# A change to a kernel

A Trainium2 kernel in raw Bass. Each change is traced through the code before it is run; then its result is given, and at the end why.

## The inputs

From the reference program:

~~~python
kernel_name = 'mk_prb_d1_jaxref_r4_27c7b6'
~~~

The reference program's inputs, by name, type and shape:

~~~text
L0_attn_x: float32 [4, 1024, 256]
L0_attn_W: float32 [512, 256]
L0_ffn_Wq: float32 [256, 256]
L0_ffn_Wk_c: float32 [256, 64]
L0_ffn_Wv_c: float32 [256, 64]
L0_ffn_Wk: float32 [64, 256]
L0_ffn_Wv: float32 [64, 256]
L0_ffn_Wo: float32 [256, 256]
L0_ffn_W_shared_in: float32 [256, 1024]
L0_ffn_W_shared_out: float32 [512, 256]
L0_ffn_W1_shared: float32 [256, 1024]
L0_ffn_W2_experts: float32 [8, 512, 256]
L0_ffn_Wg_gate: float32 [256, 2]
L0_ffn_We_gate: float32 [256, 8]
L0_ffn_group_bias: float32 [2]
L0_ffn_expert_bias: float32 [8]
L0_ffn_norm1_w: float32 [256]
L0_ffn_norm2_w: float32 [256]
~~~

## The kernel

This version passes the check below. Parts that the changes do not touch are left out, as marked.

~~~python
import concourse.bass as bass
from concourse import mybir
from contextlib import ExitStack, contextmanager
import itertools
import math
F32 = mybir.dt.float32
BF16 = mybir.dt.bfloat16
F32R = mybir.dt.float32r
ACT = mybir.ActivationFunctionType
ALU = mybir.AluOpType
AX = mybir.AxisListType
P = 128
B, S, D = 4, 1024, 256
N = B * S
CH = 512
NCH = N // CH
TPC = CH // P
# ... lines 18 to 22 left out
HID, E = 512, 8
EPG = 4
KH = HID // P
GATES = 2 + E
CLASSES = 2 * (EPG * (EPG - 1) // 2)
TILES = N // P + CLASSES - 1
TABLE = TILES + 1
BASE, REST, SHARES = HID, HID + D, HID + 2 * D
# ... lines 31 to 36 left out
PASSES = ((HI, HI), (HI, LO), (LO, HI))
# ... lines 38 to 57 left out
        self.sp, self.passed = sp, passed
    def ge(self, sem, value):
        self.sp.wait_ge(sem, value)
        self.sp.sem_inc(self.passed, 1)
# ... lines 62 to 69 left out
        base = -(-nc.sbuf_base // 32) * 32
        self.base, self.all = base, ctx.enter_context(nc.sbuf_tensor("h_place", [P, 2 * self.AHEAD * PAIRS * S], F32))
        assert nc.sbuf_base == base + 2 * self.AHEAD * self.PLACE
        at = lambda name, i, dt: nc.alloc_sbuf_tensor_at(name, [P, PAIRS, S], dt, offset=base + i * self.PLACE)
# ... lines 74 to 104 left out
    def load_values(self, eng, n, signal):
        t0, h0 = (n // NG) * S, (n % NG) * GH
        eng.dma_start(self.values[:, :, :, :].rearrange("p j h d -> p j (h d)"),
                      self.dram[2][t0:t0 + S, h0 * DH:(h0 + GH) * DH]
                      .rearrange("(j p) c -> p j c", p=P)).then_inc(signal, 16)
    def places(self, r):
        return self.vh[r][:, :, :, 0:DH]
class Turning:
    LINKS = 5
    STORES = 4
    def __init__(self, nc, ctx, sem, heads, q_d, k_d):
        sb = lambda name, shape, dt=F32: ctx.enter_context(nc.sbuf_tensor(name, shape, dt))
        sems = lambda name: [sem(f"{name}{s}") for s in range(2)]
# ... lines 118 to 132 left out
        for half in range(2):
# ... lines 134 to 159 left out
def project(nc, sem, x, w_kv_t, w_q, w_kc, w_vc, w_k, w_v, rope_cos, rope_sin,
            xn_d, xnT_d, kaT_d, va_d, vh_d, causal, turning):
    with ExitStack() as ctx:
        sb = lambda name, shape, dt=F32: ctx.enter_context(nc.sbuf_tensor(name, shape, dt))
        sems = lambda name: [sem(f"{name}{s}") for s in range(2)]
# ... lines 165 to 196 left out
        made = [sems(f"p_made{j}") for j in range(7)]
# ... lines 198 to 460 left out
class CausalInputs:
# ... lines 462 to 471 left out
    def constants(self, pool):
# ... lines 473 to 478 left out
        gp.affine_select(out=self.mask[:, :], in_=self.mask[:, :], compare_op=ALU.is_ge, fill=MASKED,
                         base=0, pattern=[[-1, P]], channel_multiplier=1).then_inc(self.const_set, 1)
    def add_set(self, nc, ctx):
        s = len(self.sets)
        sb = lambda name, shape: ctx.enter_context(nc.sbuf_tensor(f"{name}{s}", shape, F32))
# ... lines 484 to 493 left out
def causal_attention(nc, sem, inputs, ya_d, heads, turning):
    with ExitStack() as ctx:
        sb = lambda name, shape, dt=F32: ctx.enter_context(nc.sbuf_tensor(name, shape, dt))
        sems = lambda name: [sem(f"{name}{s}") for s in range(2)]
# ... lines 498 to 542 left out
        with nc.Block() as block:
# ... lines 544 to 568 left out
            def _(sp):
                wait = Waits(sp, passed)
# ... lines 571 to 723 left out
class FeedForwardWeights:
    def __init__(self, nc, ctx, w_o, ws_in, ws_out, w1, w2, w_g, w_e, b_g, b_e, n1_w, n2_w):
        sb = lambda name, shape, dt=F32: ctx.enter_context(nc.sbuf_tensor(name, shape, dt))
# ... lines 727 to 733 left out
        self.shared = [sb(f"w_shared{part}", [P, KD, 2 * HID], F32R) for part in (HI, LO)]
        self.shared_out = [sb(f"w_shared_out{part}", [P, KH, D], F32R) for part in (HI, LO)]
        fan = lambda v: v.rearrange("(o n) -> o n", o=1).broadcast_to([P, v.shape[0]])
        part = lambda w: w.rearrange("(k p) m -> p k m", p=P)
# ... lines 738 to 741 left out
        self.pieces = [(part(w2[e]), [w[:, e, :, :] for w in self.experts]) for e in range(E)]
# ... lines 743 to 745 left out
class Chunk:
    def __init__(self, nc, ctx, ot_d, xn_d, rt_d):
        sb = lambda name, shape: ctx.enter_context(nc.sbuf_tensor(name, shape, F32))
# ... lines 749 to 755 left out
    def load_values(self, eng, c, signal):
        for m in range(KD):
            for g in range(2):
                src = self.dram[0][(c // 2) * NG + 2 * m + g, :, bass.ds((c % 2) * CH, CH)]\
                    .rearrange("(h w) t -> h w t", w=VW)
                at = slice(g * P // 2, (g + 1) * P // 2)
                eng.dma_start(self.val[at, m, :], src[:, 0:DH, :]).then_inc(signal, 16)
# ... lines 763 to 774 left out
class Fills:
    def __init__(self, buffers, made, free, keys):
        self.buffers, self.made, self.free = buffers, made, free
        self.n = {key: n for n, key in enumerate(keys)}
    def buffer(self, key):
        return self.buffers[self.n[key] % len(self.buffers)]
    def free_of(self, key):
        return self.free[self.n[key] % len(self.buffers)]
    def emptied(self, key):
        return self.free_of(key), self.n[key] // len(self.buffers)
    def filled(self, key):
        return self.made, self.n[key] + 1
    def released(self, key):
        return self.free_of(key), self.n[key] // len(self.buffers) + 1
class Room:
    def __init__(self, whole, start, end):
        self.whole, self.used, self.end = whole, start, end
    def take(self, *shape):
        n = math.prod(shape)
        at, self.used = self.used, self.used + n
# ... lines 795 to 800 left out
class Routing:
    SA = KD
    SENDS = TPC * 16
# ... lines 804 to 808 left out
    def __init__(self, nc, ctx, heads, ffw, chunk, idx_d):
        sem = ctx.enter_context(stage_semaphores(nc))
        sb = lambda name, shape, dt: ctx.enter_context(nc.sbuf_tensor(name, shape, dt))
        I32 = mybir.dt.int32
        self.nc, self.ffw, self.chunk, self.idx_d = nc, ffw, chunk, idx_d
        whole = HeadInputs.AHEAD * PAIRS * S
# ... lines 815 to 820 left out
        self.gt, self.ge = (large.take(TPC * 2, EPG, EPG) for s in range(2))
        self.listed_rows = large.take(P)
        self.ident, self.earlier, self.ones = (small.take(P) for i in range(3))
        self.before = small.take(1, EPG * EPG)
        self.starts, self.run = (small.take(CLASSES) for i in range(2))
        self.tokens = small.take(N // P)
# ... lines 827 to 840 left out
        self.terms = [other.take(TPC * 2, self.HALF) for i in range(2)]
# ... lines 842 to 863 left out
        self.sent = [sem(f"r_sent{s}") for s in range(2)]
# ... lines 865 to 869 left out
    def constants(self, pool):
# ... lines 871 to 890 left out
        gp.affine_select(out=ident, in_=ident, compare_op=ALU.not_equal, fill=1.0,
                         base=0, pattern=[[-1, P]], channel_multiplier=1).then_inc(done, 1)
        for square, n in ((self.before, EPG), (self.lower, CLASSES)):
            each = square[:, 0, :].rearrange("p (e j) -> p e j", j=n)
            gp.affine_select(out=each, in_=each, compare_op=ALU.is_gt, fill=0.0,
                             base=0, pattern=[[1, n], [-1, n]], channel_multiplier=0).then_inc(done, 1)
        gp.affine_select(out=earlier, in_=earlier, compare_op=ALU.is_gt, fill=0.0,
                         base=0, pattern=[[1, P]], channel_multiplier=-1).then_inc(done, 1)
# ... lines 899 to 905 left out
    def send(self, pool, c):
        if c == 0:
            pool.wait_ge(self.cleared, 16)
        pool.wait_ge(self.placed, c + 1)
        places = self.idx_d.rearrange("a t -> (a t)").rearrange("(n o) -> n o", o=1)
        for j in range(TPC):
            pool.indirect_dma_start(places, bass.IndirectOffsetOnAxis(self.sent_to[c % 2][:, j:j + 1], 0),
                                    self.tokens[:, c * TPC + j:c * TPC + j + 1], None).then_inc(self.sent[c % 2], 16)
    def gather_lists(self, pool):
        pool.wait_ge(self.located, 1)
        for s in range(2):
            pool.wait_ge(self.sent[s], NCH // 2 * self.SENDS)
        pool.indirect_dma_start(self.listed_rows[0:TABLE, :], None, self.idx_d,
                                bass.IndirectOffsetOnAxis(self.table[0:TABLE, 0:1], 0)).then_inc(self.rows_in, 16)
    def out_projection(self, pe, c, fills, tiles):
        key = ("WO", c)
# ... lines 922 to 932 left out
        key = ("XT", c)
# ... lines 934 to 941 left out
        key = ("GATE", c)
# ... lines 943 to 950 left out
    def rank_tokens(self, pe, c, fills):
        key = ("RANK", c)
        n = (TPC + 1) * CLASSES
        flat = lambda a: a.rearrange("p j c -> p (j c)")
        ps = fills.buffer(key)
        pe.wait_ge(self.flagged, c + 1)
        pe.wait_ge(*fills.emptied(key))
        self.nc.tensor.matmul(ps[:, 0, 0:n], self.earlier, flat(self.flags), start=True, stop=False)
        self.nc.tensor.matmul(ps[:, 0, 0:n], self.ones, flat(self.sums), start=False, stop=True)\
            .then_inc(fills.made, 1)
    def turn_lists(self, pe, fills):
        key = ("LISTS", 0)
        pe.wait_ge(self.rows_in, 16)
        pe.wait_ge(*fills.emptied(key))
        self.nc.tensor.transpose(fills.buffer(key)[:, 0, 0:TABLE], self.listed_rows[0:TABLE, :],
                                 self.ident[0:TABLE, 0:TABLE]).then_inc(fills.made, 1)
# ... lines 967 to 991 left out
        key = ("WO", c)
# ... lines 993 to 1004 left out
    def normalise(self, dve, c, to):
        x1 = self.x1
        dve.wait_ge(self.sd_done, c + 1)
        self.link(dve, self.nc.vector.reciprocal(self.rstd, self.sd))
        for j in range(TPC):
            ins = self.nc.vector.scalar_tensor_tensor(to[:, j, :], x1[:, j, :], self.rstd[:, j:j + 1],
                                                      self.ffw.n1[:, :], ALU.mult, ALU.mult)
        ins.then_inc(self.x1_done, 1)
    def take_turned(self, dve, c, fills):
        key = ("XT", c)
# ... lines 1015 to 1019 left out
        key, v = ("GATE", c), self.nc.vector
# ... lines 1021 to 1031 left out
    def classify(self, dve, c):
        v, ex, gsel, gp, pe, gt, ge = self.nc.vector, self.ex, self.gsel, self.gp, self.pe, self.gt, self.ge
# ... lines 1034 to 1060 left out
        for at, one, others in self.pairings():
# ... lines 1062 to 1073 left out
        at = 0
# ... lines 1075 to 1078 left out
    def weigh(self, dve, c):
        v, pe, by_group = self.nc.vector, self.pe, self.by_group(self.flags)
        lows, highs = self.terms
        for at, one, others in self.pairings():
            v.tensor_tensor(lows[:, :, at], by_group[:, :, at],
                            pe[:, :, one].broadcast_to([P, TPC * 2, others.stop - others.start]), ALU.mult)
            ins = v.tensor_tensor(highs[:, :, at], by_group[:, :, at], pe[:, :, others], ALU.mult)
        self.link(dve, ins)
        for i, terms in enumerate(self.terms):
            ins = v.tensor_reduce(self.shares[c % 2][:, :, i], terms.rearrange("p a c -> p (a c)")
                                  .rearrange("p (t c) -> p t c", t=TPC), AX.X, ALU.add)
        self.link(dve, ins)
    def place(self, dve, c, fills):
        key, v, ranks, run = ("RANK", c), self.nc.vector, self.ranks, self.run
        mine = self.ranks[:, 0:TPC, :]
        dve.wait_ge(*fills.filled(key))
        v.tensor_copy(ranks.rearrange("p t c -> p (t c)"), fills.buffer(key)[:, 0, 0:(TPC + 1) * CLASSES])\
            .then_inc(fills.free_of(key), 1)
        dve.wait_ge(*fills.released(key))
        self.link(dve, v.tensor_tensor(mine, mine, run.unsqueeze(1).broadcast_to([P, TPC, CLASSES]), ALU.add))
        self.link(dve, v.tensor_tensor(mine, mine, self.flags[:, 0:TPC, :], ALU.mult))
        self.link(dve, v.tensor_reduce(self.spot, mine, AX.X, ALU.add))
        if c >= 2:
            dve.wait_ge(self.sent[c % 2], c // 2 * self.SENDS)
        v.tensor_copy(self.sent_to[c % 2][:, :], self.spot).then_inc(self.placed, 1)
        self.link(dve, v.tensor_tensor(run, run, ranks[:, TPC, :], ALU.add))
# ... lines 1105 to 1107 left out
    def locate(self, dve):
        v, number = self.nc.vector, self.tokens[:, 0:1]
        parts = self.scratch()[0][:, 0:CLASSES * (N // P)].rearrange("p (c k) -> p c k", c=CLASSES)
        below = self.scratch()[1][:, 0:CLASSES * CLASSES].rearrange("p (c k) -> p c k", c=CLASSES)
        self.link(dve, v.tensor_tensor(self.count, self.run, self.starts, ALU.subtract))
        self.link(dve, v.tensor_tensor(parts, self.count.unsqueeze(2).broadcast_to([P, CLASSES, N // P]),
                                       self.steps.broadcast_to([P, CLASSES, N // P]), ALU.is_gt))
        self.link(dve, v.tensor_reduce(self.tiles, parts, AX.X, ALU.add))
        self.link(dve, v.tensor_tensor(below, self.tiles.unsqueeze(1).broadcast_to([P, CLASSES, CLASSES]),
                                       self.lower[:, 0, :].rearrange("p (c k) -> p c k", c=CLASSES), ALU.mult))
        self.link(dve, v.tensor_reduce(self.begin, below, AX.X, ALU.add))
        self.link(dve, v.tensor_scalar(self.under, self.begin, number, None, ALU.is_le))
        self.link(dve, v.tensor_reduce(self.before_it, self.under, AX.X, ALU.add))
        self.link(dve, v.tensor_tensor(self.under, self.under, self.begin, ALU.mult))
        self.link(dve, v.tensor_reduce(self.last_begin, self.under, AX.X, ALU.max))
        self.link(dve, v.scalar_tensor_tensor(self.row, self.before_it, float(N // P), number, ALU.mult, ALU.add))
        self.link(dve, v.scalar_tensor_tensor(self.row, self.row, -float(N // P), self.last_begin,
                                              ALU.add, ALU.subtract))
        v.tensor_scalar(self.table[:, :], self.row, float(self.EMPTY), None, ALU.min).then_inc(self.located, 1)
    def pick(self, dve):
        v = self.nc.vector
        many = [P, TABLE, CLASSES]
        under, terms = (a[:, 0:TABLE * CLASSES].rearrange("p (t c) -> p t c", t=TABLE) for a in self.scratch())
        both = self.scratch()[1][:, TABLE * CLASSES:TABLE * CLASSES + 2 * TABLE].rearrange("p (i t) -> p i t", i=2)
        self.link(dve, v.tensor_tensor(under, self.begin.unsqueeze(1).broadcast_to(many),
                                       self.number.broadcast_to(many), ALU.is_le))
        for i in range(2):
            self.link(dve, v.tensor_tensor(terms, under, self.rise[i].broadcast_to(many), ALU.mult))
            self.link(dve, v.tensor_reduce(both[:, i, :], terms, AX.X, ALU.add))
        v.tensor_copy(self.picks[:, :, :], both).then_inc(self.picked, 1)
    def take_lists(self, dve, fills, signal):
        key = ("LISTS", 0)
        dve.wait_ge(*fills.filled(key))
        self.nc.vector.tensor_copy(self.listed[:, :], fills.buffer(key)[:, 0, 0:TABLE]).then_inc(fills.free_of(key), 1)
def head_attention(nc, inputs, ot_d, ffw, chunk, routing):
    with ExitStack() as ctx:
        sb = lambda name, shape, dt=F32: ctx.enter_context(nc.sbuf_tensor(name, shape, dt))
        sem = ctx.enter_context(stage_semaphores(nc))
        sems = lambda name, n: [sem(f"{name}{i}") for i in range(n)]
        RING = HeadInputs.RING
        AHEAD = HeadInputs.AHEAD
        LOADS = HeadInputs.LOADS
        STEPS = B * NG
        NQ = S // CH
# ... lines 1152 to 1161 left out
        TILES = GH * QT
# ... lines 1163 to 1169 left out
        negm = room.take(TILES)
        mparts = sb("h_mparts", [TILES, SHIFT, P], F32R)
        sk = [ctx.enter_context(nc.psum_tensor(f"h_sk{i}", [P, CH], F32)) for i in range(BANKS)]
        sq = [ctx.enter_context(nc.psum_tensor(f"h_sq{i}", [P, SIDES, CH], F32)) for i in range(2)]
# ... lines 1174 to 1176 left out
        latest, before = {}, []
# ... lines 1178 to 1209 left out
        ROOT_AT, TURN_AT, GATES_AT, EXP_AT, COUNT_AT = 8, 10, 11, 14, 15
# ... lines 1211 to 1213 left out
        with nc.Block() as block:
            @block.gpsimd
            def _(pool):
# ... lines 1217 to 1220 left out
                nc.gpsimd.affine_select(out=ident, in_=ident, compare_op=ALU.not_equal, fill=1.0,
                                        base=0, pattern=[[-1, P]], channel_multiplier=1).then_inc(const_set, 1)
# ... lines 1223 to 1233 left out
                for n, (src, (hi, lo)) in enumerate(ffw.pieces):
                    whole = piece.rearrange("p (k m) -> p k m", m=D) if len(src.shape) == 3 else piece
                    pool.wait_ge(rests_done, n)
                    pool.dma_start(whole, src).then_inc(piece_in, 16)
                    pool.wait_ge(piece_in, n * 16 + 16)
                    nc.gpsimd.tensor_copy(hi, whole).then_inc(rounded, 1)
                    pool.wait_ge(rounded, n + 1)
                    nc.gpsimd.tensor_tensor(lo, whole, hi.bitcast(F32), ALU.subtract).then_inc(rests_done, 1)
                    if n % 6 == 1 and next_step < RING + 1:
                        spread_values(next_step)
                        next_step += 1
                for n in range(next_step, STEPS):
                    spread_values(n)
# ... lines 1247 to 1254 stand in the diff
            def _(sp):
                wait = Waits(sp, passed)
                def load(n):
                    r = n % RING
                    if n >= RING:
                        wait.ge(pv_done, (n - RING + 1) * UNITS)
                    else:
                        wait.ge(ones_set, SIDES)
                    inputs.load(sp, n, loaded[r])
                    if n > AHEAD:
                        wait.ge(spread, n - AHEAD)
                    inputs.load_values(sp, n, values_in)
                def shift(n):
                    r, slot = n % RING, turn_slot(n)
                    wait.ge(sq_free[slot % 2], slot // 2 + 1)
# ... lines 1270 to 1277 left out
                for n in range(STEPS):
                    if n == STEPS - 2:
                        for c in range(NQ):
                            sp.wait_ge(stored[c], (n - 1) * 16)
                        sp.wait_ge(rests_done, len(ffw.pieces))
                        chunk.load_sums(sp, 0, routing.inverse[:, 0, :], routing.sums_in[0])
                        chunk.load_values(sp, 0, routing.values_in)
# ... lines 1285 to 1290 left out
                sp.wait_ge(routing.sa_done, Routing.SA)
# ... lines 1292 to 1294 left out
            def _(pe):
                def item(n, m):
                    p, i, half = m // (QT * NQ), m // NQ % QT, m % NQ
# ... lines 1298 to 1306 left out
                def turn_maxima(n):
# ... lines 1308 to 1310 left out
                    nc.tensor.transpose(sq[slot % 2][0:TILES, 0, 0:P], negm, ident).then_inc(sq_made, 1)
                def score(n, w, p):
# ... lines 1313 to 1316 left out
                    emptied = [before[f + g] for g in range(SIDES) if before[f + g] is not None]
# ... lines 1318 to 1408 left out
            def _(dve):
# ... lines 1410 to 1420 left out
                def round_maxima(n):
# ... lines 1422 to 1425 left out
                    nc.vector.tensor_copy(mparts[:, HI, :], sq[slot % 2][0:TILES, 0, 0:P]).then_inc(m_rounded, 1)
# ... lines 1427 to 1445 left out
                routing.normalise(dve, 0, routing.x1)
# ... lines 1447 to 1449 left out
                routing.weigh(dve, 0)
                routing.place(dve, 0, first)
                routing.head(dve, 1)
def feed_forward(nc, inputs, heads, ya_d, ffw, routing, rows_d, hidden_d, out):
    with ExitStack() as ctx:
        sb = lambda name, shape, dt=F32: ctx.enter_context(nc.sbuf_tensor(name, shape, dt))
        sem = ctx.enter_context(stage_semaphores(nc))
        sems = lambda name, n=2: [sem(f"{name}{s}") for s in range(n)]
        n2 = ffw.n2
        w2s = ffw.experts
        wso = ffw.shared_out
# ... lines 1461 to 1464 left out
        whole = [routing.large.take(CH) for s in range(2)]
        x1p = [sb(f"f_x1p{part}", [P, KD, CH], F32R) for part in (HI, LO)]
        h = [sb(f"f_h{part}", [P, KH, CH], F32R) for part in (HI, LO)]
        rows = [Room(heads.all, 0, TPC * ROW).take(TPC, ROW), sb("f_rows", [P, TPC, ROW])]
        flat = lambda a: a.rearrange("p a b -> p (a b)")
        early = [flat(a)[:, i * HID:(i + 1) * HID] for a in (x1T, x1) for i in range(2)]
        EARLY = len(early)
        SLOTS = 2 * TPC
        slot = lambda t: rows[t % SLOTS // TPC][:, t % TPC, :]
        base = lambda t: slot(t)[:, BASE:BASE + D]
        normal = lambda c: rows[c % 2][:, :, BASE:BASE + D]
        KEPT = 4
# ... lines 1477 to 1483 stand in the diff
        hidden_stored = sems("f_hidden_stored")
        rows_stored = sem("f_rows_stored")
        x1_rounded = sem("f_x1_rounded")
        x1_split = sem("f_x1_split")
# ... lines 1488 to 1495 stand in the diff
        tile_rounded = sem("f_tile_rounded")
        squared2 = sem("f_squared2")
        ms2_done = sem("f_ms2_done")
# ... lines 1499 to 1529 stand in the diff
            def _(pool):
                def whole_ya(c):
                    pool.wait_ge(routing.xn_in, (c + 1) * 16)
                    pool.wait_ge(ya_in, (c + 1) * 16)
                    theirs = rows[c % 2][:, :, REST:REST + D]
                    nc.gpsimd.tensor_tensor(theirs, theirs, xn[:, :, :], ALU.add).then_inc(ya_whole, 1)
                def low_parts(c, i):
                    pool.wait_ge(h_rounded, c * KH + i + 1)
                    nc.gpsimd.tensor_tensor(h[LO][:, i, :], whole[i % 2], h[HI][:, i, :].bitcast(F32),
                                            ALU.subtract).then_inc(h_split, 1)
# ... lines 1540 to 1547 left out
                def scatter(t):
                    pool.wait_ge(fin_done, t + 1)
                    pool.indirect_dma_start(out, bass.IndirectOffsetOnAxis(listed[:, t:t + 1], 0), base(t), None,
# ... lines 1551 to 1565 stand in the diff
                for t in range(EARLY):
                    gather_early(t)
                pool.wait_ge(rows_stored, NCH * 16)
                AHEAD = SLOTS - 2
                for t in range(AHEAD):
                    gather(t)
                for t in range(TILES):
                    scatter(t)
                    if t + AHEAD < TILES:
                        gather(t + AHEAD)
                for s in range(SLOTS):
                    pool.wait_ge(out_sent[s], len(range(s, TILES, SLOTS)) * 16)
            @block.sync
            def _(sp):
                wait = Waits(sp, passed)
                tokens = lambda a, c: a[c * CH:(c + 1) * CH, :].rearrange("(j p) d -> p j d", p=P)
                def load_ya(c):
                    if c >= 2:
                        wait.ge(rows_stored, (c - 1) * 16)
                    sp.dma_start(rows[c % 2][:, :, REST:REST + D], tokens(ya_d, c)).then_inc(ya_in, 16)
                def load_xn(c):
                    wait.ge(ya_whole, c)
                    if c >= 2:
                        wait.ge(*fills.released(("WO", c - 1)))
                    inputs.load_xn(sp, c, routing.xn_in)
                def load_values(c):
                    wait.ge(routing.sa_done, c * Routing.SA)
# ... lines 1593 to 1599 stand in the diff
                def store_rest(c):
                    wait.ge(summed, c + 1)
                    wait.ge(ya_whole, c + 1)
# ... lines 1603 to 1626 stand in the diff
            def _(pe):
                def hidden(c, f):
                    if f == 0:
                        pe.wait_ge(x1_split, c + 1)
                    pe.wait_ge(*fills.emptied((f, c)))
                    ps = fills.buffer((f, c))
# ... lines 1633 to 1659 stand in the diff
                        pe.wait_ge(early_in[t], 16)
                    else:
                        pe.wait_ge(row_in[t % SLOTS], (t // SLOTS + 1) * 16)
                    pe.wait_ge(*fills.emptied(key))
                    given = early[t] if t < EARLY else slot(t)
                    for i in range(KH):
                        ins = nc.tensor.transpose(fills.buffer(key)[:, 0, i * P:(i + 1) * P],
# ... lines 1667 to 1697 stand in the diff
                    if t + 1 < TILES:
                        turn_tile(t + 1)
                    experts(t)
            @block.scalar
            def _(act):
                def high_parts(c):
                    if c:
                        act.wait_ge(*fills.released(("XT", c)))
                    nc.scalar.activation(x1p[HI][:, :, :], x1T, ACT.Copy).then_inc(x1_rounded, 1)
                def first_part(c, i, f):
                    act.wait_ge(*fills.released((f, c)))
                    nc.scalar.activation(h[HI][:, i, :], whole[i % 2], ACT.Copy).then_inc(h_rounded, 1)
                def hidden(c, f):
# ... lines 1711 to 1727 stand in the diff
                        .then_inc(squared2, 1)
                def root(t):
                    act.wait_ge(ms2_done, t + 1)
                    at = slice(t % KEPT, t % KEPT + 1)
                    nc.scalar.activation(sd2[:, at], ms2[:, at], ACT.Sqrt).then_inc(sd2_done, 1)
# ... lines 1733 to 1742 stand in the diff
                        high_parts(c + 1)
                        routing.exponentials(act, c + 1)
                tile_high(0)
                for t in range(TILES + 2):
                    if 2 <= t:
                        root(t - 2)
                    if t + 1 < TILES:
                        tile_high(t + 1)
                    if 1 <= t <= TILES:
                        square(t - 1)
            @block.vector
            def _(dve):
                link = lambda ins: routing.link(dve, ins)
                def low_parts(c):
                    dve.wait_ge(x1_rounded, c + 1)
                    nc.vector.tensor_tensor(x1p[LO][:, :, :], x1T, x1p[HI][:, :, :].bitcast(F32),
                                            ALU.subtract).then_inc(x1_split, 1)
# ... lines 1760 to 1798 stand in the diff
                    nc.vector.tensor_scalar(ms2[:, at], ss2[:, at], 1.0 / D, RMS_EPS, ALU.mult, ALU.add)\
                        .then_inc(ms2_done, 1)
                def final(t):
# ... lines 1802 to 1804 left out
                    link(nc.vector.scalar_tensor_tensor(base(t), base(t), rstd2[:, at], n2[:, :], ALU.mult, ALU.mult))
                    nc.vector.tensor_tensor(base(t), base(t), slot(t)[:, REST:REST + D], ALU.add).then_inc(fin_done, 1)
                low_parts(0)
# ... lines 1808 to 1840 stand in the diff
                    for j in range(TPC):
                        sum_shared(c, j)
                        if j == 1 and more:
                            routing.classify(dve, c + 1)
                    nc.vector.tensor_copy(rows[c % 2][:, :, SHARES:ROW], routing.shares[c % 2]).then_inc(summed, 1)
                tile_low(0)
                for t in range(TILES + 2):
                    if t + 1 < TILES:
                        tile_low(t + 1)
                    if 1 <= t <= TILES:
# ... lines 1851 to 1853 left out
                    if 1 <= t <= TILES:
                        mean_square(t - 1)
def layer(nc, x, w_kv_t, w_q, w_kc, w_vc, w_k, w_v, w_o, ws_in, ws_out, w1, w2, w_g, w_e, b_g, b_e, n1_w, n2_w,
          rope_cos, rope_sin, out):
    dram = lambda name, shape, dt=F32: nc.dram_tensor(name, shape, dt, kind="Internal").ap()
    tokens = x.rearrange("b s d -> (b s) d")
# ... lines 1860 to 1866 left out
    ya_d = dram("ya_d", (N, D))
    rt_d = dram("rt_d", (B, H, S))
    idx_d = dram("idx_d", (Routing.EMPTY + 1, P))
    rows_d = dram("rows_d", (N + 1, ROW))
    hidden_d = dram("hidden_d", (N + 1, HID))
    ot_d = dram("ot_d", (B * NG, P, S))
    with ExitStack() as ctx:
        heads = HeadInputs(nc, ctx, q_d, k_d, vh_d)
        with ExitStack() as first_stages:
            sem = first_stages.enter_context(stage_semaphores(nc))
            causal = CausalInputs(nc, first_stages, sem, xnT_d, kaT_d, va_d, tokens)
            turning = Turning(nc, first_stages, sem, heads, q_d, k_d)
            project(nc, sem, tokens, w_kv_t, w_q, w_kc, w_vc, w_k, w_v, rope_cos, rope_sin,
                    xn_d, xnT_d, kaT_d, va_d, vh_d, causal, turning)
            causal_attention(nc, sem, causal, ya_d, heads, turning)
        ffw = FeedForwardWeights(nc, ctx, w_o, ws_in, ws_out, w1, w2, w_g, w_e, b_g, b_e, n1_w, n2_w)
        chunk = Chunk(nc, ctx, ot_d, xn_d, rt_d)
        routing = Routing(nc, ctx, heads, ffw, chunk, idx_d)
# ... lines 1885 to 1914 left out
~~~

## The check

Each version is built for the chip and then run in the instruction-level simulator with its race detector on. The run must end, and the outputs must be finite and agree with the reference within bounds. A version can fail by a data race, a semaphore race, a deadlock, NaN or inf, wrong values, a read of memory that it has not written, or a refusal by the build. The simulator fills memory that was never written with NaN and refuses most reads of bytes that still belong to an earlier tile.

## Change 1, to the kernel above

~~~diff
--- before.py
+++ after.py
@@ -1247,8 +1247,6 @@
                 pool.wait_ge(pv_done, (STEPS - AHEAD) * UNITS)
                 pool.wait_ge(spread, STEPS - AHEAD)
                 routing.constants(pool)
-                routing.send(pool, 0)
-                pool.wait_ge(routing.sent[0], Routing.SENDS)
                 pool.wait_ge(rests_done, len(ffw.pieces))
                 pool.wait_ge(others_in, len(ffw.transfers) * 16)
             @block.sync
@@ -1477,7 +1475,7 @@
         sq = sil[0][:, 0:D]
         ss2, ms2, sd2, rstd2 = (sb(f"f_{name}", [P, KEPT]) for name in ("ss2", "ms2", "sd2", "rstd2"))
         pair = [ctx.enter_context(nc.psum_tensor(f"f_pair{i}", [P, 2, CH], F32)) for i in range(2)]
-        ob = [ctx.enter_context(nc.psum_tensor(f"f_ob{i}", [P, CH], F32)) for i in range(4)]
+        ob = [ctx.enter_context(nc.psum_tensor(f"f_ob{i}", [P, 1, CH], F32)) for i in range(4)]
         ya_in = sem("f_ya_in")
         ya_whole = sem("f_ya_whole")
         zeros_stored = sem("f_zeros_stored")
@@ -1488,8 +1486,6 @@
         h_rounded = sem("f_h_rounded")
         h_split = sem("f_h_split")
         sil_done = sems("f_sil_done")
-        tile_made = sem("f_tile_made")
-        tile_free = sems("f_tile_free", 4)
         summed = sem("f_summed")
         early_in = sems("f_early_in", EARLY)
         row_in = sems("f_row_in", SLOTS)
@@ -1499,31 +1495,33 @@
         sd2_done = sem("f_sd2_done")
         fin_done = sem("f_fin_done")
         out_sent = sems("f_out_sent", SLOTS)
-        SLOTS_OF_CHUNK = 2 * KH
-        TILE_OF = {0: 0, 1: 1, 2: 2, 7: 3}
-        PIECE_OF = {3: 0, 4: 1, 5: 2, 6: 3}
-        RANK_AT, OUT_AT, ROOT_AT, TURN_AT, GATES_AT, LISTS_AT = 1, 1, 3, 5, 7, 6
+        PARTS_OF_CHUNK = TPC + KH
+        RANK_AT, OUT_AT, ROOT_AT, NORM_AT, TURN_AT, GATES_AT, LISTS_AT = 0, 1, 2, 3, 5, 7, 7
         LASTS = NCH - 1
-        def order():
+        def pairs_order():
             for c in range(NCH):
-                more = c < LASTS
-                for f in range(SLOTS_OF_CHUNK):
+                for f in range(PARTS_OF_CHUNK):
                     yield f, c
-                    if f == RANK_AT and c:
-                        yield "RANK", c
-                    if f == OUT_AT and more:
+                    if f == OUT_AT and c < LASTS:
                         yield "WO", c + 1
-                    if f == TURN_AT and more:
+                    if f == TURN_AT and c < LASTS:
                         yield "XT", c + 1
-                    if f == LISTS_AT and not more:
-                        yield "LISTS", 0
-                    if f == GATES_AT and more:
+                    if f == GATES_AT and c < LASTS:
                         yield "GATE", c + 1
             for t in range(TILES):
                 yield "TILE", t
-        fills = Fills(pair, sem("f_made"), sems("f_free"), order())
-        SHARED_OUTS = NCH * TPC
-        bank = lambda n: (n % 4, n // 4)
+        def banks_order():
+            for c in range(NCH):
+                if c:
+                    yield "RANK", c
+                if c == LASTS:
+                    yield "LISTS", 0
+                for j in range(TPC):
+                    yield "OUT", c, j
+            for t in range(TILES):
+                yield "SUM", t
+        fills = Fills(pair, sem("f_made"), sems("f_free"), pairs_order())
+        banks = Fills(ob, sem("f_tile_made"), sems("f_tile_free", 4), banks_order())
         passed = sem("f_passed")
         with nc.Block() as block:
             @block.gpsimd
@@ -1551,15 +1549,14 @@
                                             bounds_check=N - 1, oob_is_err=False).then_inc(out_sent[t % SLOTS], 16)
                 whole_ya(0)
                 for c in range(NCH):
-                    if c:
-                        routing.send(pool, c)
+                    routing.send(pool, c)
+                    for i in range(KH):
+                        low_parts(c, i)
+                        if i == 1 and c == LASTS:
+                            routing.gather_lists(pool)
                     if c < LASTS:
                         whole_ya(c + 1)
-                    else:
-                        routing.gather_lists(pool)
-                    for i in range(KH):
-                        low_parts(c, i)
-                pool.wait_ge(*fills.released(("LISTS", 0)))
+                pool.wait_ge(*banks.released(("LISTS", 0)))
                 pool.wait_ge(zeros_stored, 2 * 16)
                 for s in range(2):
                     pool.wait_ge(hidden_stored[s], NCH * 16)
@@ -1593,7 +1590,7 @@
                     inputs.load_values(sp, c, routing.values_in)
                     routing.load_inverses(sp, wait.ge, c)
                 def store_hidden(c):
-                    wait.ge(*fills.released((SLOTS_OF_CHUNK - 1, c)))
+                    wait.ge(*fills.released((TPC - 1, c)))
                     given = rows[c % 2][:, :, 0:HID]
                     sp.dma_start(tokens(hidden_d, c), given).then_inc(hidden_stored[c % 2], 16)
                     sp.dma_start(tokens(rows_d, c)[:, :, 0:HID], given).then_inc(hidden_stored[c % 2], 16)
@@ -1603,24 +1600,24 @@
                     sp.dma_start(tokens(rows_d, c)[:, :, BASE:ROW], rows[c % 2][:, :, BASE:ROW])\
                         .then_inc(rows_stored, 16)
                 load_ya(0)
+                load_ya(1)
                 for b in range(1, B):
                     inputs.load_sums(sp, b, routing.inverse[:, b, :], routing.sums_in[b])
                 load_xn(1)
-                load_ya(1)
                 zeros = routing.zeros
                 sp.dma_start(rows_d[N, :].rearrange("(p m) -> p m", m=9), zeros[0:ROW // 9, :]).then_inc(zeros_stored, 16)
                 sp.dma_start(hidden_d[N, :].rearrange("(p m) -> p m", p=P), zeros[:, 0:HID // P])\
                     .then_inc(zeros_stored, 16)
                 load_values(2)
                 for c in range(NCH):
+                    if c and c + 1 < NCH:
+                        load_ya(c + 1)
+                    store_hidden(c)
+                    if c + 3 < NCH:
+                        load_values(c + 3)
                     if c + 2 < NCH:
                         load_xn(c + 2)
-                    if c + 3 < NCH:
-                        load_values(c + 3)
-                    store_hidden(c)
                     store_rest(c)
-                    if c + 2 < NCH:
-                        load_ya(c + 2)
                 for s in range(SLOTS):
                     sp.wait_ge(out_sent[s], len(range(s, TILES, SLOTS)) * 16)
             @block.tensor
@@ -1633,27 +1630,31 @@
                     for half in range(2):
                         terms = [(k, a, b) for k in range(KD) for a, b in PASSES]
                         for n, (k, a, b) in enumerate(terms):
-                            if f in TILE_OF:
-                                left = x1p[b][:, k, TILE_OF[f] * P:(TILE_OF[f] + 1) * P]
+                            if f < TPC:
+                                left = x1p[b][:, k, f * P:(f + 1) * P]
                                 right = ffw.routed[a][:, k, half * HID:(half + 1) * HID]
                             else:
-                                at = half * HID + PIECE_OF[f] * P
+                                at = half * HID + (f - TPC) * P
                                 left, right = ffw.shared[a][:, k, at:at + P], x1p[b][:, k, :]
                             ins = nc.tensor.matmul(ps[:, half, :], left, right, start=n == 0, stop=n == len(terms) - 1)
                     ins.then_inc(fills.made, 1)
-                def output(to, lhs, weight):
-                    terms = [(i, left, right) for i in range(KH) for left, right in PASSES]
+                def output(to, lhs, weight, pieces=range(KH)):
+                    terms = [(i, left, right) for i in pieces for left, right in PASSES]
                     for n, (i, left, right) in enumerate(terms):
-                        ins = nc.tensor.matmul(to, lhs(left, i), weight(right, i),
-                                               start=n == 0, stop=n == len(terms) - 1)
+                        ins = nc.tensor.matmul(to, lhs(left, i), weight(right, i), start=i == 0 and n == 0,
+                                               stop=i == KH - 1 and n == len(terms) - 1)
                     return ins
-                def shared(c, j):
-                    b, used = bank(c * TPC + j)
-                    pe.wait_ge(tile_free[b], used)
-                    if j == 0:
-                        pe.wait_ge(h_split, (c + 1) * KH)
-                    output(ob[b][:, 0:D], lambda part, i: h[part][:, i, j * P:(j + 1) * P],
-                           lambda part, i: wso[part][:, i, :]).then_inc(tile_made, 1)
+                def shared(c):
+                    for pieces in (range(KH - 1), range(KH - 1, KH)):
+                        pe.wait_ge(h_split, c * KH + pieces.stop)
+                        for j in range(TPC):
+                            key = ("OUT", c, j)
+                            if pieces.start == 0:
+                                pe.wait_ge(*banks.emptied(key))
+                            ins = output(banks.buffer(key)[:, 0, 0:D], lambda part, i: h[part][:, i, j * P:(j + 1) * P],
+                                         lambda part, i: wso[part][:, i, :], pieces)
+                            if pieces.stop == KH:
+                                ins.then_inc(banks.made, 1)
                 def turn_tile(t):
                     key = ("TILE", t)
                     if t < EARLY:
@@ -1667,31 +1668,30 @@
                                                   given[:, i * P:(i + 1) * P], ident)
                     ins.then_inc(fills.made, 1)
                 def experts(t):
-                    b, used = bank(SHARED_OUTS + t)
+                    key = ("SUM", t)
                     both = [pe.value_load(picks[0:1, i, t:t + 1], min_val=0, max_val=E - 1) for i in range(2)]
-                    pe.wait_ge(tile_free[b], used)
+                    pe.wait_ge(*banks.emptied(key))
                     pe.wait_ge(*fills.released(("TILE", t)))
                     for i, e in enumerate(both):
-                        ins = output(ob[b][:, i * D:(i + 1) * D],
+                        ins = output(banks.buffer(key)[:, 0, i * D:(i + 1) * D],
                                      lambda part, k: h[part][:, t % KH, k * P:(k + 1) * P],
                                      lambda part, k: w2s[part][:, bass.ds(e, 1), k, :])
-                    ins.then_inc(tile_made, 1)
+                    ins.then_inc(banks.made, 1)
                 for c in range(NCH):
                     more = c < LASTS
-                    for f in range(SLOTS_OF_CHUNK):
+                    for f in range(PARTS_OF_CHUNK):
                         hidden(c, f)
                         if f == RANK_AT and c:
-                            routing.rank_tokens(pe, c, fills)
+                            routing.rank_tokens(pe, c, banks)
                         if f == OUT_AT and more:
                             routing.out_projection(pe, c + 1, fills, range(TPC))
                         if f == TURN_AT and more:
                             routing.turn_tokens(pe, c + 1, fills, normal(c + 1))
                         if f == LISTS_AT and not more:
-                            routing.turn_lists(pe, fills)
+                            routing.turn_lists(pe, banks)
                         if f == GATES_AT and more:
                             routing.gates(pe, c + 1, fills)
-                    for j in range(TPC):
-                        shared(c, j)
+                    shared(c)
                 pe.wait_ge(routing.picked, 1)
                 turn_tile(0)
                 for t in range(TILES):
@@ -1711,17 +1711,16 @@
                     key = (f, c)
                     act.wait_ge(*fills.filled(key))
                     if c or f >= 2:
-                        act.wait_ge(*fills.released((f - 2, c) if f >= 2 else (f - 2 + SLOTS_OF_CHUNK, c - 1)))
+                        act.wait_ge(*fills.released((f - 2, c) if f >= 2 else (f - 2 + PARTS_OF_CHUNK, c - 1)))
                     nc.scalar.activation(sil[f % 2], fills.buffer(key)[:, 0, :], ACT.Silu).then_inc(sil_done[f % 2], 1)
                 def tile_high(t):
                     key = ("TILE", t)
                     act.wait_ge(*fills.filled(key))
-                    act.wait_ge(tile_made, SHARED_OUTS + max(t - KH + 1, 0))
+                    act.wait_ge(*banks.filled(("SUM", t - KH) if t >= KH else ("OUT", LASTS, TPC - 1)))
                     nc.scalar.activation(h[HI][:, t % KH, :], fills.buffer(key)[:, 0, :], ACT.Copy)\
                         .then_inc(tile_rounded, 1)
                 def square(t):
-                    b, used = bank(SHARED_OUTS + t)
-                    act.wait_ge(tile_free[b], used + 1)
+                    act.wait_ge(*banks.released(("SUM", t)))
                     if t:
                         act.wait_ge(squared2, t)
                     nc.scalar.activation(sq, base(t), ACT.Square, accum_out=ss2[:, t % KEPT:t % KEPT + 1])\
@@ -1733,10 +1732,10 @@
                 high_parts(0)
                 for c in range(NCH):
                     more = c < LASTS
-                    for f in range(SLOTS_OF_CHUNK):
+                    for f in range(PARTS_OF_CHUNK):
                         hidden(c, f)
-                        if f in PIECE_OF:
-                            first_part(c, PIECE_OF[f], f)
+                        if f >= TPC:
+                            first_part(c, f - TPC, f)
                         if f == ROOT_AT and more:
                             routing.root(act, c + 1)
                     if more:
@@ -1760,39 +1759,39 @@
                 def gate_hidden(c, f):
                     key = (f, c)
                     dve.wait_ge(sil_done[f % 2], c * KH + f // 2 + 1)
-                    if f in TILE_OF:
+                    if f < TPC:
                         if f == 0 and c >= 2:
                             dve.wait_ge(hidden_stored[c % 2], c // 2 * 2 * 16)
-                        to = rows[c % 2][:, TILE_OF[f], 0:HID]
+                        to = rows[c % 2][:, f, 0:HID]
                     else:
-                        n = c * KH + PIECE_OF[f]
+                        n = c * KH + f - TPC
                         if n >= 2:
                             dve.wait_ge(h_split, n - 1)
-                        to = whole[PIECE_OF[f] % 2]
+                        to = whole[f % 2]
                     nc.vector.tensor_tensor(to, sil[f % 2], fills.buffer(key)[:, 1, :], ALU.mult)\
                         .then_inc(fills.free_of(key), 1)
                 def sum_shared(c, j):
-                    b, used = bank(c * TPC + j)
-                    dve.wait_ge(tile_made, c * TPC + j + 1)
+                    key = ("OUT", c, j)
+                    dve.wait_ge(*banks.filled(key))
                     both = rows[c % 2][:, j, BASE:BASE + D]
-                    nc.vector.tensor_tensor(both, ob[b][:, 0:D], both, ALU.add)\
-                        .then_inc(tile_free[b], 1)
+                    nc.vector.tensor_tensor(both, banks.buffer(key)[:, 0, 0:D], both, ALU.add)\
+                        .then_inc(banks.free_of(key), 1)
                 def tile_low(t):
                     key = ("TILE", t)
                     dve.wait_ge(tile_rounded, t + 1)
                     nc.vector.tensor_tensor(h[LO][:, t % KH, :], fills.buffer(key)[:, 0, :],
                                             h[HI][:, t % KH, :].bitcast(F32), ALU.subtract).then_inc(fills.free_of(key), 1)
                 def sums(t):
-                    b, used = bank(SHARED_OUTS + t)
-                    dve.wait_ge(tile_made, SHARED_OUTS + t + 1)
+                    key = ("SUM", t)
+                    dve.wait_ge(*banks.filled(key))
                     dve.wait_ge(row_in[t % SLOTS], (t // SLOTS + 1) * 16)
                     for i in range(2):
-                        ins = nc.vector.scalar_tensor_tensor(base(t), ob[b][:, i * D:(i + 1) * D],
+                        ins = nc.vector.scalar_tensor_tensor(base(t), banks.buffer(key)[:, 0, i * D:(i + 1) * D],
                                                              slot(t)[:, SHARES + i:SHARES + i + 1], base(t),
                                                              ALU.mult, ALU.add)
                         if i == 0:
                             link(ins)
-                    ins.then_inc(tile_free[b], 1)
+                    ins.then_inc(banks.free_of(key), 1)
                 def mean_square(t):
                     at = slice(t % KEPT, t % KEPT + 1)
                     dve.wait_ge(squared2, t + 1)
@@ -1808,33 +1807,33 @@
                 nc.vector.tensor_copy(normal(0), x1)
                 for c in range(NCH):
                     more = c < LASTS
-                    for f in range(SLOTS_OF_CHUNK):
+                    for f in range(PARTS_OF_CHUNK):
                         gate_hidden(c, f)
-                        if f == 0 and c:
-                            routing.weigh(dve, c)
                         if f == RANK_AT and c:
-                            routing.place(dve, c, fills)
+                            routing.place(dve, c, banks)
                         if f == OUT_AT and more:
                             routing.residual(dve, c + 1, fills)
-                        if f == 2 and more:
                             routing.squares(dve, c + 1)
                         if f < B - 1 and c == 0:
                             routing.invert(dve, f + 1)
+                        if f == 1 and not more:
+                            routing.locate(dve)
                         if f == 2 and not more:
-                            routing.locate(dve)
-                        if f == 3 and not more:
                             routing.pick(dve)
-                        if f == 4 and more:
+                        if f == NORM_AT:
+                            if more:
+                                if c:
+                                    dve.wait_ge(rows_stored, c * 16)
+                                routing.normalise(dve, c + 1, normal(c + 1))
                             if c:
-                                dve.wait_ge(rows_stored, c * 16)
-                            routing.normalise(dve, c + 1, normal(c + 1))
+                                routing.weigh(dve, c)
                         if f == TURN_AT:
                             if c + 2 < NCH:
                                 routing.head(dve, c + 2)
                             if more:
                                 routing.take_turned(dve, c + 1, fills)
                         if f == LISTS_AT and not more:
-                            routing.take_lists(dve, fills, None)
+                            routing.take_lists(dve, banks, None)
                     if more:
                         routing.route(dve, c + 1, fills)
                         low_parts(c + 1)
~~~

### Trace

1. Inventory, in diff order.
 - Head stage, Pool: `routing.send(pool, 0)` and its wait on `sent[0]` go away.
 - `ob` becomes `[P, 1, CH]`, four tensors; `tile_made` and `tile_free` move into a second `Fills`, `banks`.
 - Orders: `pairs_order` per chunk is 0,1,WO,2,3,4,5,XT,6,7,GATE; `banks_order` is RANK, LISTS, OUT, then SUM.
 - Pool: `send(c)` for every c, `gather_lists` after `low_parts(7, 1)`, `whole_ya(c + 1)` after the low parts.
 - SP: `store_hidden` waits on `(TPC - 1, c)`; `load_ya(1)` moves ahead of `load_sums` and `load_xn(1)`; the loop is reordered.
 - PE: parts 0..3 are tiles, 4..7 are pieces; `shared` runs in two passes.
 - ACT and DVE: names follow; `weigh`, `squares`, `locate`, `pick` and `normalise` move.

2. Removed head-stage send. In the new code `send(0)` runs after `whole_ya(0)`, with waits `cleared` 16 and `placed` 1; `place(0)` stays in the head stage. `place(2)` waits `sent[0] >= 64`, which only the four DMAs of `send(0)` can supply, since `send(2)` needs `placed` 3. `gather_lists` waits 4*64 on each `sent`. The removed wait therefore has later waits that cover its use.

3. Bank numbers. Chunk 0 gives OUT n=0..3, banks 0..3. Chunk 1 gives RANK n=4 (bank 0), OUT n=5..8 (banks 1,2,3,0). Chunk 7 gives RANK 34, LISTS 35, OUT 36..39 (banks 0..3); SUM starts at 40. RANK 1 waits for `free[0] >= 1`, from `sum_shared(0, 0)`. OUT(7,3), bank 3, waits for LISTS, which `take_lists` frees before any sum of chunk 7. The increments of `made` follow n: RANK at f=0, LISTS at f=7, then OUT in j order during the second pass. RANK uses 5*12=60 columns and LISTS 44, both inside 512.

4. Are the split accumulation groups safe? First pass: pieces 0..2, `start` only at i=0,n=0. Second pass: i=3, `start` false, `stop` at n=2. Between passes four groups stay open, one in each bank, and the Trainium skill's PSUM page limits a start's clearing to its own bank. No other matmul touches these banks between passes. In `experts` the second half's start clears bits only after the first half is complete. Correct sums.

5. Reuse of `h`, `whole` and `x1p`. ACT writes `h[HI][:, 0, :]` for chunk c+1 after `fills.filled((4, c+1))`, and PE issues that matmul group after `shared(c)`; the skill's TensorE page has matmuls complete in program order. Piece n into `whole` waits `h_split >= n-1`, so the buffer's previous piece was split. `to = whole[f % 2]` matches `whole[i % 2]` since TPC is 4. `tile_high(4)` waits for SUM 0; tiles 0..3 wait for OUT(7,3).

6. Could chunk 7 stall? Pool needs `located` after piece 1's low part. DVE calls `locate` at f=1, then gates 4 and 5, so `located` comes first. Gate 7 needs `h_split` 30, pieces 0 and 1, both ahead of `gather_lists` on Pool. PE's `turn_lists` then gets `rows_in`. There is no cycle.

7. DVE moves. `squares` now directly follows `residual`. Whether `residual` links its result is in left-out lines; the earlier gate between them waited only on `sil_done`, whose f=2 chain needs part 0's release, not WO's. `weigh(7)` now follows `locate` and `pick`; whether `scratch()` overlays `flags` or `pe` is left out. No finding rests on either. `normalise(c+1)` waits `rows_stored >= c*16`, covering the last store of that half of `rows`.

8. SP start. The old order was `load_ya(0)`, sums, `load_xn(1)`, `load_ya(1)`. The new one prints:
 `load_ya(0)`
 `load_ya(1)`
 with `if c >= 2: wait.ge(rows_stored, ...)` inside, so neither call waits. Both end in `.then_inc(ya_in, 16)` on the one semaphore `ya_in`. Pool's `whole_ya(0)` does `pool.wait_ge(ya_in, (c + 1) * 16)`, which is 16. Can increments of the second load meet that wait?

9. Formerly `load_xn(1)` stood between them: `wait.ge(ya_whole, c)` with c=1. `ya_whole` reaches 1 only when `whole_ya(0)` has passed its wait of 16 and completed its add. That wait kept `load_ya(1)` from being issued until the first count had been consumed. In the new order it comes after both loads. Nothing else separates them: no instruction lies between the two starts on SP.

10. The skill's DMA page says that a DMA's up to 16 engines finish independently and each adds 1, and that two DMAs in flight sharing one semaphore can let a wait pass before the earlier has fully landed. It also says issue order on one queue does not give completion order. Value 16 may thus be, for instance, 15 from chunk 0 and 1 from chunk 1, or wholly the second load. Pool would then add `xn` to `rows[0][:, :, REST:REST + D]` while bytes of it are still being written. A data race on those bytes is the consequence; the ambiguous wait is its cause.

11. Later loads, for comparison. `load_ya(2)` at c=1 follows `load_xn(2)` of iteration 0, which waits `ya_whole >= 2`. `load_ya(7)` at c=6 follows `load_xn(7)` of iteration 5, waiting `ya_whole >= 7`. These are ordered; only the pair 0 and 1 is exposed.

12. Remaining SP cycle check: iteration c issues `load_ya(c+1)`, which needs `store_rest(c-1)`, issued an iteration earlier. `load_values(c+3)` needs `head(c+2)` at DVE f=5 of chunk c, and `load_xn(c+2)` needs `whole_ya(c+1)`, reached after Pool's low parts of chunk c. None waits on `store_rest(c)`, so no cycle forms.

13. Weighing. The bank scheme, two-pass accumulation and orders hold on the printed lines. The two unordered loads on `ya_in` are certain by structure and stand at the beginning of the feed-forward stage. The forecast is a failure by a semaphore race: the wait for 16 in `whole_ya(0)` can be met by increments of either load.

Verdict before the run: it fails with a semaphore race (chance of passing: 6 in 100).

### Result

The version failed with a semaphore race.

~~~text
SemaphoreRace: Pool (I-12525) waits for semaphore $124 f_ya_in >= 16, which can be met by SP (I-13085) (incremented it to 16) and also by SP (I-13086) (incremented it to 32): on hardware the wait may pass after either.
~~~

## Trying a fix

Steps 8 to 10 found this fault: Pool's wait in `whole_ya(0)` is `f_ya_in >= 16`; SP I-13085 and I-13086 are `load_ya(0)` and `load_ya(1)`. One semaphore per half of `rows` separates them and keeps both loads early.

~~~diff
--- before.py
+++ after.py
@@ -1477,5 +1477,5 @@
         pair = [ctx.enter_context(nc.psum_tensor(f"f_pair{i}", [P, 2, CH], F32)) for i in range(2)]
         ob = [ctx.enter_context(nc.psum_tensor(f"f_ob{i}", [P, 1, CH], F32)) for i in range(4)]
-        ya_in = sem("f_ya_in")
+        ya_in = sems("f_ya_in")
         ya_whole = sem("f_ya_whole")
         zeros_stored = sem("f_zeros_stored")
@@ -1529,5 +1529,5 @@
                 def whole_ya(c):
                     pool.wait_ge(routing.xn_in, (c + 1) * 16)
-                    pool.wait_ge(ya_in, (c + 1) * 16)
+                    pool.wait_ge(ya_in[c % 2], (c // 2 + 1) * 16)
                     theirs = rows[c % 2][:, :, REST:REST + D]
                     nc.gpsimd.tensor_tensor(theirs, theirs, xn[:, :, :], ALU.add).then_inc(ya_whole, 1)
@@ -1580,5 +1580,5 @@
                     if c >= 2:
                         wait.ge(rows_stored, (c - 1) * 16)
-                    sp.dma_start(rows[c % 2][:, :, REST:REST + D], tokens(ya_d, c)).then_inc(ya_in, 16)
+                    sp.dma_start(rows[c % 2][:, :, REST:REST + D], tokens(ya_d, c)).then_inc(ya_in[c % 2], 16)
                 def load_xn(c):
                     wait.ge(ya_whole, c)
~~~

Chunks 0 and 1 now count on different semaphores. On one parity, `load_ya(c + 2)` follows `load_xn(c + 2)`, whose wait on `ya_whole` comes after the wait of `whole_ya(c)`, so no later increment can meet it. The patch costs one more semaphore. The greater risk is a second fault that the first one hid, in the moved `squares` or `weigh`, which rest partly on left-out lines. Passing is likelier than not. Chance of passing: 77 in 100.

The patched version passed the check.

The run confirms the cure: with one semaphore for each half of `rows`, the message is gone and the version passes; it was not run on a chip. Both early loads stay, and nothing of the change is given up beyond the one more semaphore. The second fault that the forecast feared in `squares` or `weigh` did not show. The three hunks belong together and were tested together.

## Why change 1 failed

The Trainium skill's DMA page gives the rule: engines finish independently, so two DMAs in flight on one semaphore can fill a count before the earlier one has landed. Before the change, `wait.ge(ya_whole, c)` in `load_xn(1)` held SP until `whole_ya(0)` had used its count. On a chip, Pool could add to rows of `rows[0]` whose `ya` bytes had not arrived.

The trace in hindsight. The forecast of a failure was right, and steps 8 to 10 decided it.

Step 10 has one false phrase, "or wholly the second load". An engine's semaphore write lands only after that engine's earlier writes. With 128 partitions each load uses 16 engines, each posting its first +1 before its second. At 16 at most 8 can come from the second load; "15 from chunk 0 and 1 from chunk 1" is possible.

Step 12 rests `load_values(c+3)` on `head`, whose body is left out. Step 7's open doubts about `residual` and `scratch()` sit in code that the patched version keeps, so its pass clears them for the checker only.

To carry over. When a DMA load is moved earlier, list the waits that stood between it and the previous load on the same semaphore. If one of them proved that the earlier load's count had been reached or consumed, and a consumer waits for that load alone, the two loads need separate semaphores or another wait between them that proves either.
